# A change to a kernel

A Trainium2 kernel in raw Bass. Each change is traced through the code before it is run; then its result is given, and at the end why.

## The inputs

From the reference program:

~~~python
kernel_name = 'mk_flamingo_gated_d1_seqx_r8_e6acc1'
~~~

The reference program's inputs, by name, type and shape:

~~~text
x: float32 [16, 56, 128]
ctx_1024: float32 [16, 1500, 128]
mask_BxS2_bf1: bool [16, 1500]
g_xattn: float32 [1]
g_ffn: float32 [1]
L0_xattn_ln1_s: float32 [128]
L0_xattn_ln1_b: float32 [128]
L0_xattn_lnc_s: float32 [128]
L0_xattn_lnc_b: float32 [128]
L0_xattn_Wq: float32 [128, 1024]
L0_xattn_Wkv: float32 [128, 2048]
L0_xattn_null_kv: float32 [2, 64]
L0_xattn_Wo: float32 [1024, 128]
L0_xattn_lno_s: float32 [128]
L0_xattn_lno_b: float32 [128]
L0_ffn_wr: float32 [128, 8]
L0_ffn_br: float32 [8]
L0_ffn_w1: float32 [8, 128, 512]
L0_ffn_b1: float32 [8, 512]
L0_ffn_w2: float32 [8, 512, 128]
L0_ffn_b2: float32 [8, 128]
~~~

## The kernel

This version passes the check below. Parts that the changes do not touch are left out, as marked.

~~~python
import concourse.bass as bass
from concourse import mybir
from contextlib import ExitStack
def gated_cross_attention_moe_kernel(nc, x, ctx, mask, cols, rows, Wq, Wkv, Wo, wr, w1, b1, w2, b2,
                                     ident_f32, ident_f16, out):
    fp32, fp16 = mybir.dt.float32, mybir.dt.float16
    ALU = mybir.AluOpType
    ACT = mybir.ActivationFunctionType
    AX = mybir.AxisListType.X
    B, NQ, D = x.shape
    NKEY = ctx.shape[1]
    INNER = Wq.shape[1]
    H = 16
    DH = INNER // H
    NP = H // 2
    E, _, F = w1.shape
    FC = F // 128
    NC = 12
    CK = NKEY // NC
    R = H * NQ
    HR = R // 2
    RT = R // 128
    KC = NC // 3
    KB = KC * CK
    NMX = 3 * RT
    TT = 2 * NQ
    NT = B // 2
    NTOK = B * NQ
    GT = NT // 2
    NG = 2
    GTOK = GT * TT
    HC = NC // 2
    ZC = 8
    PB = 4
    ATT_SCALE = float(H) ** -0.5
    W_SCALE = 64.0
    SHIFT = 10 * 0.6931471805599453
    MASKED = 60000.0
    MASK_BIAS = 1.0e37
# ... lines 40 to 42 left out
    r_dram = nc.dram_tensor("r_scratch", (2, R), fp32, kind="Internal").ap()
    es = ExitStack()
    with es:
        def sb(name, shape, dt=fp32):
            return es.enter_context(nc.sbuf_tensor(name, shape, dt))
        def sem(name):
            return es.enter_context(nc.semaphore(name))
# ... lines 50 to 56 left out
        qh = sb("qh", [D, 2, R], fp16)
        ql = sb("ql", [D, 2, R], fp16)
        PP = sb("PP", [128, 2, PB, R], fp16)
# ... lines 60 to 65 left out
        Af = sb("Af", [D, R])
# ... lines 67 to 91 left out
        T = sb("T", [D, D])
        rowmask = sb("rowmask", [D, 1])
        rowbias = sb("rowbias", [D, 1])
# ... lines 95 to 102 left out
        M = early[:, 0:H * D].rearrange("p (h d) -> p h d", d=D)
        Wq_s = early[:, 0:INNER]
        Wkv_s = early[:, INNER:3 * INNER]
        NH = 2 * FC * GTOK
# ... lines 107 to 141 left out
        S = es.enter_context(nc.psum_tensor("S", [128, 4, 512], fp32))
        A = es.enter_context(nc.psum_tensor("A", [128, 2, 512], fp32))
        X = es.enter_context(nc.psum_tensor("X", [128, 2, 512], fp32))
# ... lines 145 to 188 left out
        sim_done = sem("sim_done")
        hi_done = sem("hi_done")
        e_done = sem("e_done")
        lo_done = sem("lo_done")
        pv_done = sem("pv_done")
        a_copied = sem("a_copied")
        zth_in = [[sem(f"zth_in_{h_}_{u_}") for h_ in ("first", "second")] for u_ in ("even", "odd")]
        ztl_in = [[sem(f"ztl_in_{h_}_{u_}") for h_ in ("first", "second")] for u_ in ("even", "odd")]
        q_ready = sem("q_ready")
        qhi_done = sem("qhi_done")
        qlo_done = sem("qlo_done")
        null_done = sem("null_done")
        mx_ready = sem("mx_ready")
# ... lines 202 to 215 left out
        an_done = sem("an_done")
# ... lines 217 to 238 left out
        class Chain:
            def __init__(self, s, wait_ge):
                self.sem, self.wait_ge, self.base, self.n = s, wait_ge, 0, 0
            def wait(self):
                self.wait_ge(self.sem, self.base + self.n)
            def link(self, ins):
                ins.then_inc(self.sem, 1)
                self.n += 1
                self.wait()
        def waiter(eng, gate):
            def wait_ge(s, value):
                eng.wait_ge(s, value)
                if not isinstance(value, int):
                    eng.sem_inc(gate, 1)
            return wait_ge
        def ahead(b, c):
            return (b, c + 2) if c + 2 < NC else (b + 1, c + 2 - NC)
        Y_PE, Y_DVE, X1_DVE, XT_PE, XT_ACT = 9, 13, 22, 24, 29
        EXPERTS_SPLIT = {0: (0, 1), 1: (2, 3), B - 2: (4, 5), B - 1: (6, 7)}
        EXPERTS_LOADED = {0: (2, 3), 1: (4, 5), B - 2: (6, 7)}
        def flags(b):
            return dict(main=b >= 0, prep=b + 1 < B, znext=b + 2 < B, load=b + 3 < B,
                        tail=b >= 1, b_ge2=b >= 2, y=b >= 2 and b % 2 == 0, t0y=b >= 3 and b % 2 == 1,
                        prev=b >= 0, wexp=EXPERTS_SPLIT.get(b, ()), wload=EXPERTS_LOADED.get(b, ()),
                        group=b == B - 1)
        MAXIMA = {0: (0, 1, 2), 1: (3, 4, 5), 2: (6, 7), 3: (8, 9, 10), 4: (11, 12), 5: (13, 14, 15), 6: (16, 17),
                  7: (18, 19, 20)}
        STATS = {8: range(0, 4), 9: range(4, 8), 11: range(8, 12)}
        STEADY = [flags(4), flags(5)]
        for f_ in STEADY:
            f_["load"] = True
        def iterate(eng, body, last):
            for b in (-1, 0, 1):
                body(b, b % 2, flags(b))
            with eng.Fori(2, last - 1, 2) as i:
                body(i, 0, STEADY[0])
                body(i + 1, 1, STEADY[1])
            for b in range(last, B):
                body(b, b % 2, flags(b))
        block = es.enter_context(nc.Block())
        @block.sync
        def _(sp):
# ... lines 281 to 293 left out
            def load_expert(e):
                if e >= 2:
                    sp.wait_ge(wsplit, e - 1)
                sp.dma_start(wst[:, e % 2, 0, :], w1[e]).then_inc(ld_we[e % 2], 16)
                sp.dma_start(wst[:, e % 2, 1, :].rearrange("p (f d) -> p f d", d=D),
                             w2[e].rearrange("(f p) d -> p f d", p=128)).then_inc(ld_we[e % 2], 16)
# ... lines 300 to 302 left out
            def move_null(n, p):
                wait_ge(null_done, 2 * n + 2)
                sp.dma_start(mx4[:, p, 3, :], nullrow[0:1, :].rearrange("o (r t) -> o r t", t=RT)).then_inc(null_in, 16)
            def turn(p, half):
                cs = slice(0, ZC) if half == 0 else slice(ZC, NC)
                for z, zT, landed in ((z_hi, zTh, zth_in), (z_lo, zTl, ztl_in)):
                    sp.dma_start_transpose(zT[:, p, cs, :],
                                           z[:, p, cs, :].rearrange("p c d -> p (c d)")).then_inc(landed[p][half], 16)
            def body(b, p, f):
                if f["tail"]:
                    wait_ge(a_copied, b)
                    if f["b_ge2"]:
                        wait_ge(tot_done, b - 1)
                    sp.dma_start(S7[:, :], Af[0:1, :].rearrange("o (r t) -> o r t", t=RT)).then_inc(s7_in, 16)
                if f["load"]:
                    wait_ge(zc_done, b + 2)
                    wait_ge(stats_done, b + 2)
                    sp.dma_start(raw[:, 1 - p], ctx_v[b + 3]).then_inc(ld_ctx[1 - p], 16)
                if f["prep"] and f["main"]:
                    wait_ge(split2_done, b + 2)
                    turn(1 - p, 1)
                if f["tail"]:
                    wait_ge(r_done, b)
                    sp.dma_start(r_dram[0, :].rearrange("(r t) -> r t", t=RT), R7[:, :]).then_inc(r_out, 16)
                    wait_ge(r_out, 16 * b)
                    if f["b_ge2"]:
                        wait_ge(an_done, b - 1)
                    sp.dma_start(Rb[:, :], r_dram[0:1, :].partition_broadcast(128)).then_inc(rb_in, 16)
                if f["znext"]:
                    if f["main"]:
                        wait_ge(sim_done, NC * b + NC)
                    wait_ge(split1_done, b + 3)
                    turn(p, 0)
                    if f["main"]:
                        wait_ge(t7_done, b + 1)
                    move_null(b + 2, p)
                for e in f["wload"]:
                    load_expert(e)
# ... lines 341 to 346 left out
            b = B
            sp.wait_ge(a_copied, b)
            sp.wait_ge(tot_done, b - 1)
            sp.dma_start(S7[:, :], Af[0:1, :].rearrange("o (r t) -> o r t", t=RT)).then_inc(s7_in, 16)
# ... lines 351 to 360 left out
        def _(pool):
# ... lines 362 to 375 left out
            def wide(v):
                return v.unsqueeze(2).broadcast_to([CK, NC, D])
            def znorm():
                ln_small(st[:, :, :], mu[:, :], rs[:, :], tmp1[:, :], tmp2[:, :], 1e-6)
            def centre(p):
                ins = pool.tensor_tensor(zf[:, :, :], raw[:, p], wide(mu[:, :]), ALU.subtract)
                ins.then_inc(zc_done, 1)
                return ins
            def scale():
                ch.link(pool.tensor_tensor(zf[:, :, :], zf[:, :, :], wide(rs[:, :]), ALU.mult))
# ... lines 386 to 398 left out
            def normalise(u):
                ch.link(pool.tensor_tensor(An[:, :, :], Af[:, :].rearrange("d (h n) -> d h n", n=NQ),
                                           Rb[:, :].rearrange("d (h n) -> d h n", n=NQ), ALU.mult))
                ch.link(pool.tensor_scalar(Anh[:, :, u, :], An[:, :, :], 1.0, 0.0, ALU.mult, ALU.add))
                pool.tensor_tensor(Anl[:, :, u, :], An[:, :, :], Anh[:, :, u, :], ALU.subtract).then_inc(an_done, 1)
            def total(n, p):
                wait_ge(s7_in, 16 * (n + 1))
                wait_ge(p0_done, n + 1)
                if not (isinstance(n, int) and n < 1):
                    wait_ge(r_done, n)
                pool.tensor_tensor(tot7[:, :], S7[:, :], P07[:, p, :], ALU.add).then_inc(tot_done, 1)
            def null_exponent(n, p):
                wait_ge(mneg_done, n + 1)
                if not (isinstance(n, int) and n < 1):
                    wait_ge(p0_done, n)
                pool.tensor_tensor(t7[:, :], mneg[:, :], mx4[:, p, 3, :], ALU.add).then_inc(t7_done, 1)
            def split_expert(e):
                w = wst[:, e % 2]
                pool.wait_ge(ld_we[e % 2], 32 * (e // 2 + 1))
                ch.link(pool.tensor_scalar(w, w, W_SCALE, 0.0, ALU.mult, ALU.add))
                ch.link(pool.tensor_scalar(wh[:, e], w, 1.0, 0.0, ALU.mult, ALU.add))
                pool.tensor_tensor(wl[:, e], w, wh[:, e], ALU.subtract).then_inc(wsplit, 1)
# ... lines 421 to 432 left out
            def ln_tiles(i, eps, n, gain=1.0):
                pool.wait_ge(x8_stats, i + 1)
                ln_small(st8[:, 0:n, :], mu8[:, 0:n], rs8[:, 0:n], t81[:, 0:n], t82[:, 0:n], eps, x8_small, gain)
# ... lines 436 to 439 left out
            def halves(i, cs):
                pool.wait_ge(xt_copied, i + 1)
                ch.link(pool.tensor_scalar(xTh[:, cs], xT[:, cs], 1.0, 0.0, ALU.mult, ALU.add))
                pool.tensor_tensor(xTl[:, cs], xT[:, cs], xTh[:, cs], ALU.subtract).then_inc(xhl_done, 1)
# ... lines 444 to 449 left out
            def body(b, p, f):
                if f["prep"] and f["main"]:
                    if f["tail"]:
                        wait_ge(pv_done, NC * b)
                        wait_ge(e_done, NC * b)
                    split(b + 1, 1 - p, ZC, split2_done, split2h_done)
                    rows = mbias[:, b + 1, :] if isinstance(b, int) else \
                        mbias[:, :, :].rearrange("p b c -> p (b c)")[:, bass.ds((b + 1) * NC, NC)]
                    pool.tensor_copy(mb[:, 1 - p, :], rows).then_inc(mb_done, 1)
                if f["znext"]:
                    wait_ge(stats_done, b + 3)
                    znorm()
                if f["tail"]:
                    total(b - 1, 1 - p)
                if f["znext"]:
                    wait_ge(split2_done, b + 2)
                    centre(p)
                    wait_ge(zc_done, b + 3)
                    scale()
                if f["group"]:
                    ln_tiles(1, 1e-6, GT)
                    ln_tiles(2, 1e-5, GT)
                if f["tail"]:
                    wait_ge(rb_in, 16 * b)
                    if f["b_ge2"] and p == 1:
                        wait_ge(y_ready, b - 1)
                    normalise(1 - p)
                if f["prep"] and f["main"]:
                    null_exponent(b + 1, 1 - p)
                if f["znext"]:
                    if f["main"]:
                        wait_ge(pv_done, NC * b + ZC)
                    split(b + 2, p, 0, split1_done)
                for e in f["wexp"]:
                    split_expert(e)
            LN_STEPS = 9
            PER = 1 + LN_STEPS + 1 + 2 + 2
# ... lines 487 to 511 left out
            def tiles(v):
                return v.unsqueeze(2).broadcast_to([TT, GT, D])
            def features(v):
                return v.unsqueeze(1).broadcast_to([TT, GT, D])
# ... lines 516 to 528 left out
        def _(act):
# ... lines 530 to 538 left out
            def xt_copy(i, scale, bias):
                act.wait_ge(xt_ready, i + 1)
                act.activation(xT[:, (i % 2) * GTOK:(i % 2 + 1) * GTOK], (A[:, i] if i < 2 else X[:, 1])[:, 0:GTOK],
                               ACT.Identity, scale=scale, bias=bias).then_inc(xt_copied, 1)
# ... lines 543 to 545 left out
            for s in range(4):
                h0 = 8 * (s // 2) + s % 2
                act.wait_ge(g_ready, s + 1)
                act.activation(Gh[:, h0:h0 + 7:2, :], S[:, s, :].rearrange("p (t d) -> p t d", d=D),
                               ACT.Copy).then_inc(ghi_done, 1)
            def scores_of(c):
                return S[0:CK, 2 * (c % 2):2 * (c % 2) + 2, 0:HR]
            def exps(b, c, p):
                s = scores_of(c)
                act.wait_ge(sim_done, NC * b + c + 1)
                if not (isinstance(b, int) and NC * b + c < PB):
                    act.wait_ge(pv_done, NC * b + c + 1 - PB)
                if c == 0:
                    act.wait_ge(mb_done, b + 1)
                act.activation(s, s, ACT.Exp, bias=mb[:, p, c:c + 1]).then_inc(e_done, 1)
            def exps_hi(b, c):
                act.wait_ge(e_done, NC * b + c + 1)
                act.activation(Ph[:, c % PB, :].rearrange("p (a r) -> p a r", a=2), scores_of(c),
                               ACT.Copy).then_inc(hi_done, 1)
            def value_copy(k):
                h0 = 8 * (k // 2) + k % 2
                act.wait_ge(m_ready, k + 1)
                act.activation(M[:, h0:h0 + 7:2, :], A[:, k % 2, :].rearrange("p (t d) -> p t d", d=D),
                               ACT.Copy, scale=W_SCALE).then_inc(m_copied, 1)
            def queries(n, p, j):
                query_hi(n, p, j, X[:, j, 0:HR])
                if j == 0:
                    act.wait_ge(null_in, 16 * n)
                null_scores(j, X[0:1, j, 0:HR])
            def query_hi(n, p, j, bank):
                act.wait_ge(q_ready, 2 * n + j + 1)
                act.activation(qh[:, p, j * HR:(j + 1) * HR], bank, ACT.Identity,
                               scale=rowmask[:, 0:1], bias=rowbias[:, 0:1]).then_inc(qhi_done, 1)
            def queries_hi(n, p):
                for j in range(2):
                    query_hi(n, p, j, X[:, j, 0:HR])
            def queries_null(n):
                act.wait_ge(null_in, 16 * n)
                act.wait_ge(qlo_done, 2 * n + 2)
                act.activation(nullrow[0:1, :].rearrange("o (a r) -> o a r", a=2), X[0:1, :, 0:HR], ACT.Identity,
                               scale=1.0 / W_SCALE, bias=rowbias[0:1, 0:1]).then_inc(null_done, 2)
            def null_scores(j, row):
                act.activation(nullrow[0:1, j * HR:(j + 1) * HR], row, ACT.Identity,
                               scale=1.0 / W_SCALE, bias=rowbias[0:1, 0:1]).then_inc(null_done, 1)
            def body(b, p, f):
                nb, np_ = b + 1, 1 - p
                for c in range(NC):
                    exp_slot = (f["main"] and c + 2 < NC) or (f["prep"] and c + 2 >= NC)
                    shifts_early = c == 9 and f["prep"] and f["main"]
                    if c == 10 and f["znext"] and f["main"]:
                        queries_hi(b + 2, p)
                    if c == 11 and not f["main"]:
                        queries(b + 2, p, 1)
                    if exp_slot:
                        exps(*ahead(b, c), p if c + 2 < NC else np_)
                    if shifts_early:
                        shifts(nb, np_)
                    if exp_slot:
                        exps_hi(*ahead(b, c))
                    if c == 10 and f["znext"] and f["main"]:
                        queries_null(b + 2)
                    if c == 9 and not f["main"]:
                        shifts(nb, np_)
                    if c == 10 and not f["main"]:
                        act.wait_ge(nv_ready, 1)
                        act.activation(NVb[:, :], A[0:TT, 0, 0:D], ACT.Copy).then_inc(m_copied, 1)
                        act.wait_ge(b1_ready, 1)
                        act.activation(b1T[:, :], A[:, 1, 0:E * FC], ACT.Copy).then_inc(b1_copied, 1)
                    if c == 10 and not f["main"]:
                        queries(b + 2, p, 0)
                    if c == 2 and f["main"]:
                        null_weight(b, p)
                    if c == NC - 1 and f["main"] and f["prep"]:
                        a_copy(b, f["tail"])
                    if f["group"] and c == 9:
                        xt_copy(2, 1.0, 0.0)
            def shifts(nb, np_):
                act.wait_ge(mt_ready, nb + 1)
                act.activation(qh[0:1, np_, :].rearrange("o (r t) -> o r t", t=RT),
                               X[0:1, :, :].rearrange("o a r -> o (a r)")[:, 0:R]
                               .rearrange("o (t r) -> o r t", t=RT), ACT.Copy).then_inc(slot_done, 1)
            def null_weight(b, p):
                act.wait_ge(t7_done, b + 1)
                act.activation(P07[:, p, :], t7[:, :], ACT.Exp, bias=shift0[:, 0:1]).then_inc(p0_done, 1)
            def a_copy(b, b_ge1):
                act.wait_ge(pv_done, NC * b + NC)
                if b_ge1:
                    act.wait_ge(an_done, b)
                act.activation(Af[:, :].rearrange("d (a r) -> d a r", a=2), A[:, :, 0:HR],
                               ACT.Copy).then_inc(a_copied, 1)
            value_copy(0)
            for j in range(2):
                query_hi(0, 0, j, S[:, 2 + j, 0:HR])
            for j in range(2):
                null_scores(j, S[0:1, 2 + j, 0:HR])
            for k in range(1, 4):
# ... lines 642 to 652 left out
            def hidden(g):
                n, f = divmod(g, FC)
                s = S[:, g % 4, 0:GTOK]
                act.wait_ge(h_ready, g + 1)
                act.activation(s, s, ACT.Gelu, scale=1.0 / W_SCALE,
                               bias=b1T[:, FC * (n % E) + f:FC * (n % E) + f + 1]).then_inc(gf_done, 1)
                act.wait_ge(gf_done, g + 1)
                if n >= 2:
                    act.wait_ge(ye_ready, GT * (n - 1))
                act.activation(gh[:, n % 2, f, :], s, ACT.Copy).then_inc(gh_done, 1)
            def one_hot_copy(g):
                act.wait_ge(ohT_ready, g + 1)
                act.activation(onehT[:, g * GT:(g + 1) * GT, :].rearrange("e t n -> e (t n)"), X[0:E, 1, 0:GTOK],
                               ACT.Copy).then_inc(ohT_copied, 1)
            def bias2_copy(g):
                act.wait_ge(b2_ready, g + 1)
                if g:
                    act.wait_ge(moe_fin, g)
                act.activation(b2s[:, :, :].rearrange("p t d -> p (t d)"), X[0:TT, 1, :],
                               ACT.Copy).then_inc(b2_copied, 1)
# ... lines 673 to 685 left out
        def _(dve):
            ch = Chain(dve_step, dve.wait_ge)
            def stats(dst, src, n, done):
                for c in range(n):
                    ins = dve.bn_stats(dst[:, c, :], src[:, c, :])
                ins.then_inc(done, 1)
            def wide8(v, n=NT):
                return v.unsqueeze(2).broadcast_to([TT, n, D])
            def wide12(v):
                return v.unsqueeze(2).broadcast_to([CK, NC, D])
            def apply_norm(i, dst, src, n, done):
                dve.wait_ge(x8_small, i + 1)
                ch.link(dve.tensor_tensor(dst, src, wide8(mu8[:, 0:n], n), ALU.subtract))
                ins = dve.tensor_tensor(dst, dst, wide8(rs8[:, 0:n], n), ALU.mult)
                ch.link(ins) if done is None else ins.then_inc(done, 1)
            def build_t():
                dve.wait_ge(const_ready, 1)
                dve.wait_ge(ld_cols, 16)
                dve.wait_ge(ld_idf, 16)
                ch.link(dve.tensor_scalar(T[:, :], idf[:, :], lnc_s, None, ALU.mult))
                ch.link(dve.tensor_scalar(T[0:1, :], T[0:1, :], 0.0, lnc_s[0:1, :], ALU.mult, ALU.subtract))
                ch.link(dve.tensor_copy(T[:, 0:1], lnc_b))
                dve.tensor_copy(nvrep[:, :], nv_c.broadcast_to([128, TT])).then_inc(t_ready, 1)
            def mask_columns():
                dve.wait_ge(ld_m, 16)
                ch.link(dve.tensor_copy(maskf[:, :, :], mask_s[:, :, :]))
                ch.link(dve.tensor_scalar(mbias[:, :, :], maskf[:, :, :], 1.0, MASK_BIAS, ALU.subtract, ALU.mult))
                ch.link(dve.tensor_scalar(mbias[:, :, :], mbias[:, :, :], SHIFT - 2.0, None, ALU.add))
                dve.tensor_scalar(mcol[:, :, :], maskf[:, :, :], 1.0 - MASKED, MASKED, ALU.mult,
                                  ALU.add).then_inc(mask_ready, 1)
            def g_low(s):
                h0 = 8 * (s // 2) + s % 2
                dve.wait_ge(ghi_done, s + 1)
                dve.tensor_tensor(Gl[:, h0:h0 + 7:2, :], S[:, s, :].rearrange("p (t d) -> p t d", d=D),
                                  Gh[:, h0:h0 + 7:2, :], ALU.subtract).then_inc(glo_done, 1)
            def halves():
                dve.wait_ge(xt_copied, 3)
                ch.link(dve.tensor_copy(xTh[:, 0:GTOK], xT[:, 0:GTOK]))
                dve.tensor_tensor(xTl[:, 0:GTOK], xT[:, 0:GTOK], xTh[:, 0:GTOK], ALU.subtract).then_inc(xhl_done, 1)
# ... lines 725 to 777 left out
            def tokens():
                ts = slice(0, GT)
                dve.wait_ge(x8_small, 3)
                ch.link(dve.tensor_tensor(xn[:, ts, :], x_s[:, ts, :], wide8(mu8[:, 0:GT], GT), ALU.subtract))
                dve.tensor_tensor(xn[:, ts, :], xn[:, ts, :], wide8(rs8[:, 0:GT], GT), ALU.mult).then_inc(xt_in, 1)
            def route(g):
                ts = slice(g * GT, (g + 1) * GT)
                scg, eq, oh = sc[:, ts, :], eqm[:, ts, :], oneh[:, ts, :]
                erow_w = erow[:, :].unsqueeze(1).broadcast_to([TT, GT, E])
                dve.wait_ge(sc_ready, g + 1)
                dve.tensor_tensor(scg, X[0:TT, 1, 0:GT * E].rearrange("p (t e) -> p t e", e=E),
                                  br_r.unsqueeze(1).broadcast_to([TT, GT, E]), ALU.add).then_inc(sc_copied, 1)
                dve.wait_ge(sc_copied, g + 1)
                ch.link(dve.reduce_max(scm[:, ts], scg, AX))
                ch.link(dve.tensor_tensor(eq, scg, scm[:, ts].unsqueeze(2).broadcast_to([TT, GT, E]), ALU.is_equal))
                ch.link(dve.tensor_tensor(eq, eq, erow_w, ALU.mult))
                ch.link(dve.tensor_reduce(esel[:, ts], eq, AX, ALU.min))
                ch.link(dve.tensor_tensor(oh, erow_w, esel[:, ts].unsqueeze(2).broadcast_to([TT, GT, E]), ALU.is_equal))
                dve.tensor_scalar(onehs[:, ts, :], oh, 1.0 / W_SCALE, None, ALU.mult).then_inc(oneh_done, 1)
            def sub(b, c):
                k = c % PB
                dve.wait_ge(hi_done, NC * b + c + 1)
                dve.tensor_tensor(Pl[:, k, :].rearrange("p (a r) -> p a r", a=2),
                                  S[0:CK, 2 * (c % 2):2 * (c % 2) + 2, 0:HR],
                                  Ph[:, k, :].rearrange("p (a r) -> p a r", a=2), ALU.subtract).then_inc(lo_done, 1)
            def reciprocals(b):
                dve.wait_ge(tot_done, b + 1)
                dve.reciprocal(R7[:, :], tot7[:, :]).then_inc(r_done, 1)
            def take_y(b, bank):
                dve.wait_ge(y_ready, b)
                dst = y_s[:, :, :].rearrange("p t d -> p (t d)")
                lo_ = (b - 2) * (D // 2)
                v = dst[:, lo_:lo_ + D] if isinstance(b, int) else dst[:, bass.ds(lo_, D)]
                dve.scalar_tensor_tensor(v, X[0:TT, bank, 0:D], 1.0 / W_SCALE, NVb[:, :], ALU.mult,
                                         ALU.add).then_inc(y_done, 2)
            def queries(n, p, j, banks=X, early=False):
                if early:
                    dve.wait_ge(null_done, 2 * n + j + 1)
                else:
                    dve.wait_ge(qhi_done, 2 * n + j + 1)
                dve.scalar_tensor_tensor(ql[:, p, j * HR:(j + 1) * HR], banks[:, j, 0:HR], rowmask[:, 0:1],
                                         qh[:, p, j * HR:(j + 1) * HR], ALU.mult,
                                         ALU.subtract).then_inc(qlo_done, 1)
            def a_copy(b, b_ge1):
                dve.wait_ge(pv_done, NC * b + NC)
                if b_ge1:
                    dve.wait_ge(an_done, b)
                dve.tensor_copy(Af[:, :].rearrange("d (a r) -> d a r", a=2), A[:, :, 0:HR]).then_inc(a_copied, 1)
            def context_stats(n, p, ks, ld_value):
                if ks[0] == 0:
                    dve.wait_ge(zc_done, n)
                    dve.wait_ge(ld_ctx[p], ld_value)
                for k in ks:
                    ins = dve.bn_stats(st[:, k, :], raw[:, p, k, :])
                if ks[-1] == NC - 1:
                    ins.then_inc(stats_done, 1)
            def reduce(nb, np_, j):
                dve.wait_ge(mx_ready, NMX * nb + j + 1)
                dve.reduce_max(mx4[:, np_].rearrange("q k t -> q (k t)")[:, j:j + 1], X[:, j % 2, 0:KB],
                               AX).then_inc(mx_red, 1)
            def body(b, p, f):
                nb, np_ = b + 1, 1 - p
                for c in range(NC):
                    if f["prep"]:
                        for j in MAXIMA.get(c, ())[:2]:
                            reduce(nb, np_, j)
                    if c == 8 and f["prep"]:
                        dve.wait_ge(mx_red, NMX * (nb + 1))
                        dve.wait_ge(null_in, 16 * (nb + 1))
                        if f["prev"]:
                            dve.wait_ge(t7_done, nb)
                        dve.tensor_reduce(mneg[:, :], mx4[:, np_].rearrange("q k t -> q t k"), AX, ALU.max,
                                          negate=True).then_inc(mneg_done, 1)
                    if c == 10 and f["znext"] and f["main"]:
                        queries(b + 2, p, 0)
                        queries(b + 2, p, 1)
                    if c == 11 and not f["main"]:
                        queries(b + 2, p, 1, early=True)
                    if c in STATS and f["load"]:
                        context_stats(b + 3, 1 - p, STATS[c], 16 * ((b - p) // 2 + 2 + p) if isinstance(b, int)
                                      else (b - p) * 8 + 32 + 16 * p)
                    if (f["main"] and c + 2 < NC) or (f["prep"] and c + 2 >= NC):
                        sub(*ahead(b, c))
                    if c == 10 and not f["main"]:
                        queries(b + 2, p, 0, early=True)
                    if f["prep"]:
                        for j in MAXIMA.get(c, ())[2:]:
                            reduce(nb, np_, j)
                    if f["group"]:
                        if c == 0:
                            dve.wait_ge(y_done, NT)
                            stats(st8, y_s[:, 0:GT, :], GT, x8_stats)
                        if 2 <= c <= 4:
                            residual(2 * (c - 2))
                            residual(2 * (c - 2) + 1)
                        if c == 7:
                            tokens()
                        if c == 9:
                            halves()
                        if c == 11:
                            route(0)
                    if c == 4 and f["tail"]:
                        reciprocals(b - 1)
                    if c == NC - 1 and f["y"]:
                        take_y(b, 0)
            queries(0, 0, 0, S[:, 2:4, :], early=True)
            queries(0, 0, 1, S[:, 2:4, :], early=True)
            for b in (-1, 0, 1):
                body(b, b % 2, flags(b))
            n0 = ch.n
            with dve.Fori(2, B - 5, 2) as i:
                body(i, 0, STEADY[0])
                body(i + 1, 1, STEADY[1])
                assert ch.n == n0
            for b in range(B - 4, B):
                body(b, b % 2, flags(b))
            YB = [A[0:TT, 0, 0:D], A[0:TT, 1, 0:D], X[0:TT, 0, 0:D]]
            def gather(n, t):
                k, e = GT * n + t, n % E
                tile = (n // E) * GT + t
                dve.wait_ge(ye_ready, k + 1)
                if e == 0:
                    dve.tensor_scalar(moe[:, tile, :], YB[k % 3], onehs[:, tile, e:e + 1], None,
                                      ALU.mult).then_inc(ye_done, 1)
                else:
                    dve.wait_ge(ye_done, k - GT + 1)
                    dve.scalar_tensor_tensor(moe[:, tile, :], YB[k % 3], onehs[:, tile, e:e + 1], moe[:, tile, :],
                                             ALU.mult, ALU.add).then_inc(ye_done, 1)
            def low(g):
                n, f = divmod(g, FC)
                dve.wait_ge(gh_done, g + 1)
                dve.tensor_tensor(gl[n % 2][:, f, :], S[:, g % 4, 0:GTOK], gh[:, n % 2, f, :],
                                  ALU.subtract).then_inc(gl_done, 1)
            def finish(g):
                ts = slice(g * GT, (g + 1) * GT)
                dve.wait_ge(ye_done, GT * E * (g + 1))
                dve.wait_ge(b2_copied, g + 1)
                dve.tensor_tensor(moe[:, ts, :], moe[:, ts, :], b2s[:, :, :], ALU.add).then_inc(moe_fin, 1)
                dve.wait_ge(moe_fin, g + 1)
                dve.scalar_tensor_tensor(xn[:, ts, :], moe[:, ts, :], gates[:, 1:2], x_s[:, ts, :], ALU.mult,
                                         ALU.add).then_inc(fin_done, 1)
            for g in range(NG * E * FC):
                if g == 2:
# ... lines 921 to 941 left out
        def _(pe):
# ... lines 943 to 962 left out
            def head_product(s, i, lhs, rhs, bank):
                h = 8 * (s // 2) + s % 2 + 2 * i
                r0 = DH * (h % 2)
                return mm(bank[:, i * D:(i + 1) * D], lhs[r0:r0 + DH, h // 2, :], rhs[r0:r0 + DH, h // 2, :],
                          start=True, stop=True)
            def transpose_tokens(i, t0, bank):
                pe.wait_ge(xt_in, i + 1)
                for t in range(GT):
                    ins = pe.transpose(bank[:, t * TT:(t + 1) * TT], xn[:, t0 + t, :], idf[0:TT, 0:TT])
                ins.then_inc(xt_ready, 1)
# ... lines 973 to 980 left out
            def value_step(k):
                if k < 16:
                    s, i = divmod(k, 4)
                    if i == 0:
                        pe.wait_ge(*((xt_copied, s + 1) if s < 2 else (m_copied, s - 1)))
                    ins = head_product(s, i, WvT, Wo_s, A[:, s % 2, :])
                    if i == 3:
                        ins.then_inc(m_ready, 1)
                elif k < 16 + NP:
                    t = k - 16
                    if t == 0:
                        pe.wait_ge(m_copied, 3)
                    ins = mm(A[0:TT, 0, 0:D], nvrep[:, :], Wo_s[:, t, :], start=(t == 0), stop=(t == NP - 1))
                    if t == NP - 1:
                        ins.then_inc(nv_ready, 1)
                else:
                    pe.wait_ge(ld_f, 16 * 4)
                    pe.wait_ge(m_copied, 4)
                    pe.transpose(A[:, 1, 0:E * FC], b1_s[:, :], idf[0:E * FC, 0:E * FC]).then_inc(b1_ready, 1)
            def turned(n, p):
                return 16 * ((n - p) // 2 + 1) if isinstance(n, int) else (n - p) * 8 + 16
            def sim(b, c, p):
                if c == 0:
                    pe.wait_ge(slot_done, b + 1)
                    pe.wait_ge(qlo_done, 2 * b + 2)
                    for half in range(2):
                        pe.wait_ge(zth_in[p][half], turned(b, p))
# ... lines 1008 to 1010 left out
                for n, (z, q) in enumerate(((zTh, qh), (zTh, ql), (zTl, qh))):
                    for a in range(2):
                        ins = mm(S[:, 2 * (c % 2) + a, 0:HR], z[:, p, c, :], q[:, p, a * HR:(a + 1) * HR],
                                 start=(n == 0), stop=(n == 2))
                ins.then_inc(sim_done, 1)
            def pv(b, c, p, b_ge1, half):
                if c == 0 and half == 0:
                    if b_ge1:
                        pe.wait_ge(a_copied, b)
                    else:
                        pe.wait_ge(m_copied, 5)
                        pe.wait_ge(m_split, 1)
                        pe.wait_ge(b1_copied, 1)
                k, n = c % PB, 0
                if half == 0:
                    pe.wait_ge(hi_done, NC * b + c + 1)
                for z, q, a in ((zh, Ph, 0), (zh, Ph, 1), (zl, Ph, 0), (zl, Ph, 1), (zh, Pl, 0), (zh, Pl, 1)):
                    if n // 3 == half:
                        if n == 4:
                            pe.wait_ge(lo_done, NC * b + c + 1)
                        ins = mm(A[:, a, 0:HR], z[:, p, c, :], q[:, k, a * HR:(a + 1) * HR],
                                 start=(c == 0 and n < 2), stop=(c == NC - 1 and n >= 4))
                    n += 1
                if half == 1:
                    ins.then_inc(pv_done, 1)
            def queries(n, p, j, n_ge1, banks=X):
                if n_ge1 and j == 0:
                    pe.wait_ge(slot_done, n)
                xh, xl = (v[:, n * NQ:(n + 1) * NQ] if isinstance(n, int) else v[:, bass.ds(n * NQ, NQ)]
                          for v in (xTh, xTl))
                for i in range(H // 2):
                    h = j * (H // 2) + i
                    o = banks[:, j, i * NQ:(i + 1) * NQ]
                    mm(o, Gh[:, h, :], xh, start=True, stop=False)
                    mm(o, Gh[:, h, :], xl, start=False, stop=False)
                    ins = mm(o, Gl[:, h, :], xh, start=False, stop=True)
                ins.then_inc(q_ready, 1)
            def aux(b, p, c, part, f):
                nb, np_ = b + 1, 1 - p
                if part < len(MAXIMA.get(c, ())):
                    j = MAXIMA[c][part]
                    blk, t = divmod(j, RT)
                    if j == 0:
                        pe.wait_ge(zth_in[np_][0], turned(nb, np_))
                        if f["t0y"]:
                            pe.wait_ge(y_done, b - 1)
                        if f["main"]:
                            pe.wait_ge(qlo_done, 2 * nb + 2)
                            pe.wait_ge(null_done, 2 * nb + 2)
                        else:
                            pe.wait_ge(qhi_done, 2)
                    if j >= 2:
                        pe.wait_ge(mx_red, NMX * nb + j - 1)
                    if j == 2 * RT:
                        pe.wait_ge(zth_in[np_][1], turned(nb, np_))
                    mm(X[:, j % 2, 0:KB].rearrange("p (c k) -> p c k", k=CK), qh[:, np_, t:R:RT],
                       zTh[:, np_, blk * KC:(blk + 1) * KC, 0:CK], start=True, stop=True).then_inc(mx_ready, 1)
                    if not f["main"] and j % 2:
                        value_step(4 + j // 2)
                if c == 8 and not f["main"] and part == 1:
                    value_step(14)
                    value_step(15)
                if c == 8 and part == 2:
                    pe.wait_ge(mneg_done, nb + 1)
                    for t in range(RT):
                        ins = mm(X[0:1, t // 4, (t % 4) * 128:(t % 4 + 1) * 128], mneg[:, t:t + 1], idh[:, :],
                                 start=True, stop=True)
                    ins.then_inc(mt_ready, 1)
                    if not f["main"]:
                        for k in range(16, 17 + NP):
                            value_step(k)
                if c == (9 if f["main"] else 10) and part == 2 and f["znext"]:
                    queries(b + 2, p, 0, True)
                    queries(b + 2, p, 1, True)
            def project(b, bank):
                pe.wait_ge(an_done, b)
                for h in range(H):
                    ah, al = (v[:, h, :, :].rearrange("d u n -> d (u n)") for v in (Anh, Anl))
                    y = X[0:TT, bank, 0:D]
                    mm(y, ah, Mh[:, h, :], start=(h == 0), stop=False)
                    mm(y, ah, Ml[:, h, :], start=False, stop=False)
                    ins = mm(y, al, Mh[:, h, :], start=False, stop=(h == H - 1))
                ins.then_inc(y_ready, 2)
            def body(b, p, f):
                for c in range(NC):
                    scores = f["main"] if c + 2 < NC else f["prep"]
                    if c == 10 and f["main"]:
                        pv(b, c, p, f["tail"], 0)
                        pv(b, c, p, f["tail"], 1)
                    experts = f["group"] and c == NC - 1
                    if experts:
                        route(0)
                        pv(b, c, p, f["tail"], 0)
                        up(0)
                        up(1)
                        pv(b, c, p, f["tail"], 1)
                    if scores:
                        sim(*ahead(b, c), p if c + 2 < NC else 1 - p)
                    for part in range(3):
                        if f["prep"]:
                            aux(b, p, c, part, f)
                        if f["main"] and c != 10 and not experts and part < 2:
                            pv(b, c, p, f["tail"], part)
                    if f["group"] and c == 9:
                        transpose_tokens(1, 0, X[:, 1])
                    if experts:
                        up(2)
                        up(3)
                    if c == NC - 1 and f["y"]:
                        if f["znext"]:
                            pe.wait_ge(qlo_done, 2 * b + 5)
                            pe.wait_ge(null_done, 2 * b + 6)
                        else:
                            pe.wait_ge(slot_done, b + 2)
                        project(b, 0)
            def route(g):
                pe.wait_ge(xt_copied, g + 3)
                for t in range(GT):
                    tile = g * GT + t
                    ins = mm(X[0:TT, 1, t * E:(t + 1) * E], xT[:, tile * TT:(tile + 1) * TT], wr_s[:, :],
                             start=True, stop=True)
                ins.then_inc(sc_ready, 1)
            def one_hot(g):
                pe.wait_ge(oneh_done, g + 1)
                for t in range(GT):
                    ins = pe.transpose(X[0:E, 1, t * TT:(t + 1) * TT], oneh[:, g * GT + t, :], idf[0:TT, 0:TT])
                ins.then_inc(ohT_ready, 1)
            def bias2(g):
                pe.wait_ge(ohT_copied, g + 1)
                for t in range(GT):
                    ins = mm(X[0:TT, 1, t * D:(t + 1) * D], onehT[:, g * GT + t, :], b2_s[:, :],
                             start=True, stop=True)
                ins.then_inc(b2_ready, 1)
            def up(g):
                n, f = divmod(g, FC)
                e = n % E
                if g < 4:
                    pe.wait_ge(lo_done, NC * B - 1 + g // 2)
                else:
                    pe.wait_ge(gl_done, g - 3)
                if f == 0:
                    pe.wait_ge(wsplit, e + 1)
                    pe.wait_ge(xhl_done, 3 + n // E)
                xs = slice((n // E) * GTOK, (n // E + 1) * GTOK)
                for i, (w, xx) in enumerate(((wh, xTh), (wh, xTl), (wl, xTh))):
                    ins = mm(S[:, g % 4, 0:GTOK], w[:, e, 0, f * 128:(f + 1) * 128], xx[:, xs],
                             start=(i == 0), stop=(i == 2))
                ins.then_inc(h_ready, 1)
            YB = [A[0:TT, 0, 0:D], A[0:TT, 1, 0:D], X[0:TT, 0, 0:D]]
# ... lines 1160 to 1186 left out
            LEAD = FC + 1
# ... lines 1188 to 1208 left out
_INS = ['Wq', 'Wkv', 'Wo', 'wr', 'w1', 'b1', 'w2', 'b2']
def kernel(**inputs):
# ... lines 1211 to 1216 left out
    def give(name, a):
        arrays[name] = a
        args.append(nc.dram_tensor(name, a.shape, _mybir.dt.from_np(a.dtype), kind="ExternalInput").ap())
# ... lines 1220 to 1223 left out
    give("cols_dram", _np.stack([inputs["L0_xattn_lnc_s"], inputs["L0_xattn_lnc_b"], inputs["L0_xattn_ln1_s"],
                                 inputs["L0_xattn_ln1_b"], _np.tile(nk, 2), _np.tile(nv, 2)], axis=1))
# ... lines 1226 to 1232 left out
    args.append(nc.dram_tensor("out_dram", (16, 56, 128), _mybir.dt.float32, kind="ExternalOutput").ap())
# ... lines 1234 to 1237 left out
~~~

## The check

Each version is built for the chip and then run in the instruction-level simulator with its race detector on. The run must end, and the outputs must be finite and agree with the reference within bounds. A version can fail by a data race, a semaphore race, a deadlock, NaN or inf, wrong values, a read of memory that it has not written, or a refusal by the build. The simulator fills memory that was never written with NaN and refuses most reads of bytes that still belong to an earlier tile. The race detector takes semaphore waits and drains, with what follows from them, as order. Queue order serves between TensorE's matmuls and transposes, except in the row-tile case below; on another engine it does not order a compute instruction's write after an earlier compute instruction's read, whatever the distance. It also counts as data races, when nothing orders them, two engines on one PSUM bank and 32-partition quadrant, reads included; two matmuls from different row tiles of one tiling mode into one bank and quadrant; and two Pool instructions in which different Q7 cores both read or both write the same 16 partitions, the cores being counted from each operand's start partition. A wait on an engine's compute instruction covers its earlier compute instructions. Most reads of SBUF or PSUM bytes last written under another tensor's name are refused, padding included.

## Change 1, to the kernel above

~~~diff
--- before.py
+++ after.py
@@ -192,6 +192,7 @@
         lo_done = sem("lo_done")
         pv_done = sem("pv_done")
         a_copied = sem("a_copied")
+        a2_copied = sem("a2_copied")
         zth_in = [[sem(f"zth_in_{h_}_{u_}") for h_ in ("first", "second")] for u_ in ("even", "odd")]
         ztl_in = [[sem(f"ztl_in_{h_}_{u_}") for h_ in ("first", "second")] for u_ in ("even", "odd")]
         q_ready = sem("q_ready")
@@ -261,9 +262,7 @@
                         tail=b >= 1, b_ge2=b >= 2, y=b >= 2 and b % 2 == 0, t0y=b >= 3 and b % 2 == 1,
                         prev=b >= 0, wexp=EXPERTS_SPLIT.get(b, ()), wload=EXPERTS_LOADED.get(b, ()),
                         group=b == B - 1)
-        MAXIMA = {0: (0, 1, 2), 1: (3, 4, 5), 2: (6, 7), 3: (8, 9, 10), 4: (11, 12), 5: (13, 14, 15), 6: (16, 17),
-                  7: (18, 19, 20)}
-        STATS = {8: range(0, 4), 9: range(4, 8), 11: range(8, 12)}
+        STATS = {7: range(0, HC), 10: range(HC, NC)}
         STEADY = [flags(4), flags(5)]
         for f_ in STEADY:
             f_["load"] = True
@@ -311,6 +310,7 @@
             def body(b, p, f):
                 if f["tail"]:
                     wait_ge(a_copied, b)
+                    wait_ge(a2_copied, b)
                     if f["b_ge2"]:
                         wait_ge(tot_done, b - 1)
                     sp.dma_start(S7[:, :], Af[0:1, :].rearrange("o (r t) -> o r t", t=RT)).then_inc(s7_in, 16)
@@ -576,9 +576,6 @@
                 act.wait_ge(q_ready, 2 * n + j + 1)
                 act.activation(qh[:, p, j * HR:(j + 1) * HR], bank, ACT.Identity,
                                scale=rowmask[:, 0:1], bias=rowbias[:, 0:1]).then_inc(qhi_done, 1)
-            def queries_hi(n, p):
-                for j in range(2):
-                    query_hi(n, p, j, X[:, j, 0:HR])
             def queries_null(n):
                 act.wait_ge(null_in, 16 * n)
                 act.wait_ge(qlo_done, 2 * n + 2)
@@ -591,21 +588,18 @@
                 nb, np_ = b + 1, 1 - p
                 for c in range(NC):
                     exp_slot = (f["main"] and c + 2 < NC) or (f["prep"] and c + 2 >= NC)
-                    shifts_early = c == 9 and f["prep"] and f["main"]
-                    if c == 10 and f["znext"] and f["main"]:
-                        queries_hi(b + 2, p)
                     if c == 11 and not f["main"]:
                         queries(b + 2, p, 1)
                     if exp_slot:
                         exps(*ahead(b, c), p if c + 2 < NC else np_)
-                    if shifts_early:
-                        shifts(nb, np_)
                     if exp_slot:
                         exps_hi(*ahead(b, c))
-                    if c == 10 and f["znext"] and f["main"]:
+                    if c == 7 and f["prep"]:
+                        shifts(nb, np_)
+                    if c == 8 and f["znext"] and f["main"]:
+                        query_hi(b + 2, p, 0, X[:, 0, 0:HR])
+                    if c == 9 and f["znext"] and f["main"]:
                         queries_null(b + 2)
-                    if c == 9 and not f["main"]:
-                        shifts(nb, np_)
                     if c == 10 and not f["main"]:
                         act.wait_ge(nv_ready, 1)
                         act.activation(NVb[:, :], A[0:TT, 0, 0:D], ACT.Copy).then_inc(m_copied, 1)
@@ -631,8 +625,7 @@
                 act.wait_ge(pv_done, NC * b + NC)
                 if b_ge1:
                     act.wait_ge(an_done, b)
-                act.activation(Af[:, :].rearrange("d (a r) -> d a r", a=2), A[:, :, 0:HR],
-                               ACT.Copy).then_inc(a_copied, 1)
+                act.activation(Af[:, 0:HR], A[:, 0, 0:HR], ACT.Copy).then_inc(a_copied, 1)
             value_copy(0)
             for j in range(2):
                 query_hi(0, 0, j, S[:, 2 + j, 0:HR])
@@ -814,15 +807,24 @@
                 if early:
                     dve.wait_ge(null_done, 2 * n + j + 1)
                 else:
-                    dve.wait_ge(qhi_done, 2 * n + j + 1)
+                    dve.wait_ge(qhi_done, n + 3)
                 dve.scalar_tensor_tensor(ql[:, p, j * HR:(j + 1) * HR], banks[:, j, 0:HR], rowmask[:, 0:1],
                                          qh[:, p, j * HR:(j + 1) * HR], ALU.mult,
                                          ALU.subtract).then_inc(qlo_done, 1)
+            def query_hi(n, p):
+                dve.wait_ge(q_ready, 2 * n + 2)
+                ch.link(dve.tensor_scalar(qh[:, p, HR:R], X[:, 1, 0:HR], rowmask[:, 0:1], rowbias[:, 0:1], ALU.mult,
+                                          ALU.add))
             def a_copy(b, b_ge1):
                 dve.wait_ge(pv_done, NC * b + NC)
                 if b_ge1:
                     dve.wait_ge(an_done, b)
                 dve.tensor_copy(Af[:, :].rearrange("d (a r) -> d a r", a=2), A[:, :, 0:HR]).then_inc(a_copied, 1)
+            def a_half(b, b_ge1):
+                dve.wait_ge(pv_done, NC * b + NC)
+                if b_ge1:
+                    dve.wait_ge(an_done, b)
+                dve.tensor_copy(Af[:, HR:R], A[:, 1, 0:HR]).then_inc(a2_copied, 1)
             def context_stats(n, p, ks, ld_value):
                 if ks[0] == 0:
                     dve.wait_ge(zc_done, n)
@@ -839,16 +841,16 @@
                 nb, np_ = b + 1, 1 - p
                 for c in range(NC):
                     if f["prep"]:
-                        for j in MAXIMA.get(c, ())[:2]:
+                        for j in range(3 * c, min(3 * c + 3, NMX)):
                             reduce(nb, np_, j)
-                    if c == 8 and f["prep"]:
+                    if c == 6 and f["prep"]:
                         dve.wait_ge(mx_red, NMX * (nb + 1))
                         dve.wait_ge(null_in, 16 * (nb + 1))
                         if f["prev"]:
                             dve.wait_ge(t7_done, nb)
                         dve.tensor_reduce(mneg[:, :], mx4[:, np_].rearrange("q k t -> q t k"), AX, ALU.max,
                                           negate=True).then_inc(mneg_done, 1)
-                    if c == 10 and f["znext"] and f["main"]:
+                    if c == 9 and f["znext"] and f["main"]:
                         queries(b + 2, p, 0)
                         queries(b + 2, p, 1)
                     if c == 11 and not f["main"]:
@@ -860,9 +862,10 @@
                         sub(*ahead(b, c))
                     if c == 10 and not f["main"]:
                         queries(b + 2, p, 0, early=True)
-                    if f["prep"]:
-                        for j in MAXIMA.get(c, ())[2:]:
-                            reduce(nb, np_, j)
+                    if c == 8 and f["znext"] and f["main"]:
+                        query_hi(b + 2, p)
+                    if c == NC - 1 and f["main"] and f["prep"]:
+                        a_half(b, f["tail"])
                     if f["group"]:
                         if c == 0:
                             dve.wait_ge(y_done, NT)
@@ -884,11 +887,14 @@
             queries(0, 0, 1, S[:, 2:4, :], early=True)
             for b in (-1, 0, 1):
                 body(b, b % 2, flags(b))
-            n0 = ch.n
+            n0, PER = ch.n, 1
             with dve.Fori(2, B - 5, 2) as i:
+                ch.base, ch.n = PER * i - 2 * PER + n0, 0
                 body(i, 0, STEADY[0])
+                assert ch.n == PER
                 body(i + 1, 1, STEADY[1])
-                assert ch.n == n0
+                assert ch.n == 2 * PER
+            ch.base, ch.n = 0, n0 + (B - 6) * PER
             for b in range(B - 4, B):
                 body(b, b % 2, flags(b))
             YB = [A[0:TT, 0, 0:D], A[0:TT, 1, 0:D], X[0:TT, 0, 0:D]]
@@ -1017,6 +1023,7 @@
                 if c == 0 and half == 0:
                     if b_ge1:
                         pe.wait_ge(a_copied, b)
+                        pe.wait_ge(a2_copied, b)
                     else:
                         pe.wait_ge(m_copied, 5)
                         pe.wait_ge(m_split, 1)
@@ -1047,8 +1054,8 @@
                 ins.then_inc(q_ready, 1)
             def aux(b, p, c, part, f):
                 nb, np_ = b + 1, 1 - p
-                if part < len(MAXIMA.get(c, ())):
-                    j = MAXIMA[c][part]
+                if c < 7:
+                    j = 3 * c + part
                     blk, t = divmod(j, RT)
                     if j == 0:
                         pe.wait_ge(zth_in[np_][0], turned(nb, np_))
@@ -1067,10 +1074,10 @@
                        zTh[:, np_, blk * KC:(blk + 1) * KC, 0:CK], start=True, stop=True).then_inc(mx_ready, 1)
                     if not f["main"] and j % 2:
                         value_step(4 + j // 2)
-                if c == 8 and not f["main"] and part == 1:
+                if c == 7 and not f["main"] and part == 0:
                     value_step(14)
                     value_step(15)
-                if c == 8 and part == 2:
+                if c == 7 and part == 1:
                     pe.wait_ge(mneg_done, nb + 1)
                     for t in range(RT):
                         ins = mm(X[0:1, t // 4, (t % 4) * 128:(t % 4 + 1) * 128], mneg[:, t:t + 1], idh[:, :],
@@ -1079,7 +1086,7 @@
                     if not f["main"]:
                         for k in range(16, 17 + NP):
                             value_step(k)
-                if c == (9 if f["main"] else 10) and part == 2 and f["znext"]:
+                if c == (8 if f["main"] else 10) and part == 2 and f["znext"]:
                     queries(b + 2, p, 0, True)
                     queries(b + 2, p, 1, True)
             def project(b, bank):
@@ -1094,9 +1101,6 @@
             def body(b, p, f):
                 for c in range(NC):
                     scores = f["main"] if c + 2 < NC else f["prep"]
-                    if c == 10 and f["main"]:
-                        pv(b, c, p, f["tail"], 0)
-                        pv(b, c, p, f["tail"], 1)
                     experts = f["group"] and c == NC - 1
                     if experts:
                         route(0)
@@ -1109,7 +1113,7 @@
                     for part in range(3):
                         if f["prep"]:
                             aux(b, p, c, part, f)
-                        if f["main"] and c != 10 and not experts and part < 2:
+                        if f["main"] and not experts and part < 2:
                             pv(b, c, p, f["tail"], part)
                     if f["group"] and c == 9:
                         transpose_tokens(1, 0, X[:, 1])
@@ -1118,7 +1122,6 @@
                         up(3)
                     if c == NC - 1 and f["y"]:
                         if f["znext"]:
-                            pe.wait_ge(qlo_done, 2 * b + 5)
                             pe.wait_ge(null_done, 2 * b + 6)
                         else:
                             pe.wait_ge(slot_done, b + 2)
~~~

### Trace

**Step 1. The diff, in order.**
- New semaphore `a2_copied`.
- `MAXIMA` goes. `STATS` becomes {7: 0..5, 10: 6..11}, with HC = 6.
- SP adds `wait_ge(a2_copied, b)` before the S7 load.
- ACT drops `queries_hi`. `shifts` moves to c == 7. `query_hi(b + 2, p, 0, X[:, 0, 0:HR])` runs at c == 8 and `queries_null` at c == 9. `a_copy` covers only `Af[:, 0:HR]` from A bank 0.
- DVE `queries` waits `qhi_done, n + 3`. New `query_hi` writes `qh[:, p, HR:R]` from X bank 1. New `a_half` writes `Af[:, HR:R]`. The maxima run three per c for c = 0..6, `mneg` is made at c == 6, `queries` moves from c == 10 to 9, and `query_hi` sits at c == 8. Chain bookkeeping gets PER = 1.
- PE `pv` adds a wait on `a2_copied`. Maxima take j = 3c + part. The shift transposes move to c == 7 part 1, and `queries(b + 2, …)` moves from c == 9 to c == 8, part 2. The early `pv` at c == 10 goes. `project` drops `wait_ge(qlo_done, 2 * b + 5)`.

**Step 2. The split copy of Af.** `a_copy` on ACT and `a_half` on DVE both run under main and prep, so b = 0..B−2, one increment each. SP in body b waits both for b, and PE in `pv(b, 0)` waits both for b. After body 0 both counts are 1, and body 1 waits for 1. Each writer waits `pv_done, NC * b + NC` and, with a tail, `an_done, b`. ACT reads A bank 0 and DVE bank 1, so they do not meet in a bank. Pool reads Af after `rb_in`, which follows SP's two waits. Of the two copy semaphores, the closing S7 load waits only `a_copied, B`; the maker of that last increment is in lines left out, and the DVE full-width `a_copy` still exists for it. Nothing adverse in the printed lines.

**Step 3. Do the counts of qhi_done fit?** n = 0 gives 2 from the prologue, and n = 1 gives 2 in body −1 through ACT `queries`, total 4. From n = 2 on there is one each: 5 at n = 2, so n + 3 = 5. At n = 3 it is 6. PE's `wait_ge(qhi_done, 2)` applies only when not main. The counts hold.

**Step 4. The DVE chain.** `query_hi` links once per body with znext and main: b = 0 and 1 add two before `n0` is taken. At i = 2, base = n0 and the first link waits n0 + 1. At i = 4, base = n0 + 2. The Fori covers 2..B−5, which is B − 6 = 10 bodies at B = 16, matching `n0 + (B - 6) * PER`. The operands of the new `tensor_scalar` are SBUF [D, 1] scalars, an X bank in PSUM and an fp16 SBUF output: a legal form.

**Step 5. Maxima and mneg.** c = 0..6 gives j = 0..20, all 21 with RT = 7. DVE reduces the same j in order, and PE waits `mx_red, NMX * nb + j - 1` before reusing a bank. Value steps on odd j are 4..13, then 14 and 15 at c == 7 part 0. `mneg` at c == 6 needs `null_in, 16 * (nb + 1)`, which SP gives in its body b − 1, and `t7_done, nb`, which Pool gives in its body b − 1. PE's wait on `mneg_done` at c == 7 comes after DVE's c == 6 work. No cycle appears.

**Step 6. STATS at c == 7.** It waits `zc_done, b + 3`, made by Pool's `centre` in body b. Pool before it in body b needs pv_done, e_done, stats_done, s7_in, p0_done, r_done and split2_done, none of which depend on DVE past c = 7 of body b. The wait also puts Pool's read of `st` before its rewrite.

**Step 7. X banks from c = 7 to 9.** PE writes X[0:1], ACT `shifts` reads it and raises slot_done to b + 2. PE `queries(b + 2)` waits `slot_done, n` = b + 2. ACT reads bank 0 after q_ready 2n + 1 while PE fills bank 1, and DVE reads bank 1 after 2n + 2. DVE's read of bank 0 follows ACT through `qhi_done, n + 3`. `queries_null` follows `qlo_done, 2 * n + 2`. For `project`, `null_done, 2 * b + 6` follows an ACT wait on qlo_done 2b + 6, so the dropped wait is covered.

**Step 8. Is slot p of qh free at c = 8?** n = b + 2 has b's parity, so the new writes go to `qh[:, p, …]`, the slot that `sim(b, c)` reads as `q[:, p, a * HR:(a + 1) * HR]`. PE issues scores two ahead: slot c = 8 issues `sim(b, 10)` and slot c = 9 issues `sim(*ahead(b, 9), p)` = `sim(b, 11)`, still with slot p since 9 + 2 < 12.

Before the change, `queries(b + 2, …)` was at c == 9 part 2, after `sim(b, 11)`, so q_ready covered that read. Now they are at c == 8 part 2, before `sim(b, 11)` is issued.

For b = 0, n = 2: ACT at c = 8 has waited sim_done 11 (in `exps(0, 10)`), then waits `q_ready, 5`, and writes `qh[:, 0, 0:HR]`. `sim(0, 11)` brings sim_done to 12, which neither writer waits for. DVE at c = 8 waits hi_done 11 and q_ready 6, then writes `qh[:, 0, HR:R]`. At c = 9 DVE `queries(2, 0, 0)` waits `qhi_done, 5` and writes `ql[:, 0, …]`, before its `sub(0, 11)`, so nothing derived from sim_done 12 stands ahead of it either.

**Step 9. Could another line order them?** PE's q_ready increment precedes `sim(0, 11)` in its queue, so it says nothing about that read. In the other direction, the printed waits of `sim` at c = 11 hold nothing about qhi_done or qlo_done; those at c == 0 are for the block's own queries. Three lines of `sim` are left out. Even if one of them held PE until the writes, block 0's last chunk would be scored with block 2's queries, which is wrong anyway. The same pattern recurs for every b with znext, at i = 2 and through b = B − 3.

The engines run independently and synchronise only by semaphores, as the Trainium skill says in its architecture overview; so ACT's and DVE's writes and PE's read have no order.

**Step 10. Weighing.** The `qh`/`ql` slot reuse is met in body 0, and the missing order is in the program on every schedule. Wrong scores for chunk 11 would follow as values, but the race detector should report the unordered accesses first. Steps 2 to 7 yielded no earlier fault. The forecast is a data race on `qh[:, p]` between ACT or DVE and the matmuls of `sim(b, 11)`.

Verdict before the run: it fails with a data race (chance of passing: 3 in 100).

### Result

The version failed with a data race.

~~~text
RaceCondition: Single-core race (core 0)
WRITE(qh) without proper synchronization with prior op READ(qh) which is PE instruction #394, but this WRITE is only synchronized with PE instructions through #369.
Prior Instruction I-3805 :  PE Matmult wait:S[lo_done]>=10 out=[dt.float32@S_set+1024:[[2048, 128], [1, 448]]] in=[dt.float16@qh_set:[[1792, 128], [1, 448]], dt.float16@zTh_set+1408:[[3072, 128], [1, 128]]] start_tensor_calc=True stop_tensor_calc=False tile_size=(128, 128) tile_position=(0, 0) 
Current Instruction I-1093 : ACT Activation wait:S[q_ready]>=5 out=[dt.float16@qh_set:[[1792, 128], [1, 448]]] in=[dt.float32@X_set:[[1024, 128], [1, 448]], dt.float32@rowbias_set:[[1, 128], [1, 1]], dt.float32@rowmask_set:[[1, 128], [1, 1]], 0] func=ActivationFunctionType.Identity  update:S[qhi_done]++1
  F
~~~

## Trying a fix

Steps 8 and 9 found this fault. The READ is `sim(0, 11)`, PE #394 with `lo_done` >= 10; the WRITE is ACT's `query_hi` at `q_ready` >= 5, covering PE only through #369. A repair must put `q_ready` behind that read, for both writing engines.

~~~diff
--- before.py
+++ after.py
@@ -1087,5 +1087,5 @@
                         for k in range(16, 17 + NP):
                             value_step(k)
-                if c == (8 if f["main"] else 10) and part == 2 and f["znext"]:
+                if c == (9 if f["main"] else 10) and part == 2 and f["znext"]:
                     queries(b + 2, p, 0, True)
                     queries(b + 2, p, 1, True)
~~~

At c == 9 part 2 the query matmuls follow `sim(b, 11)`, so `q_ready` covers its reads of `qh` and `ql` for ACT and DVE alike. Both may wait at c == 8, but PE needs only `hi_done` and `lo_done` up to 12b + 10, given at their c == 7, plus `slot_done`; no cycle appears. All counts stay. The main risk is a second fault hidden behind the first, perhaps in left-out lines. Chance of passing: 88 in 100.

The patched version passed the check.

The run confirms that the query matmuls after `sim(b, 11)` close the fault; the patched version was not run on a chip. It is a cure, and gives up the move of PE's `queries` to c == 8. "A repair must put `q_ready` behind that read" is too strong: a `sim_done` wait before each writer would order it too. "PE needs only" omits `mneg_done` at c == 7, which DVE raises at c == 6.

## Why change 1 failed

The deciding rule, from the check's text and the message, is that a wait on an engine's compute instruction covers that instruction and the engine's earlier compute instructions, not those issued after it. Before the change the last score matmuls stood ahead of the increment.

A chip is exposed as well: the Trainium skill's architecture overview says engines run in parallel and meet only through semaphores. Whether a given run there would show wrong scores was not tried.

The trace in hindsight. Steps 8 and 9 decided it, with the right pair and counts. Two side claims fail. Step 5, "which Pool gives in its body b − 1": at b = 0 this is false, since body −1 has `main` false and skips `null_exponent`; t7_done 1 must come from left-out lines, as must null_in 16 for b = −1. Step 9, "recurs for every b with znext": b = −1 has znext, but the new writers need `f["main"]`, so it is b = 0 to B − 3. The DVE writes named beside ACT's are the same fault; the patched version orders both behind the moved q_ready. It leaves the S7 tail and the `a2_copied` split as they were, so its pass speaks against the doubt in step 2. Step 9 hedged on left-out lines of `sim`.

To carry over. When a producer is moved earlier in a software pipeline and refills a parity slot, find the last read of that slot in issue order, lookahead included, and check that each writing engine waits on a semaphore raised at or after that read.
